# A change to a kernel

A Trainium2 kernel in raw Bass. Each change is traced through the code before it is run; then its result is given, and at the end why.

## The inputs

From the reference program:

~~~python
kernel_name = 'mk_xattn_ffn_d2_seqx_r8_a6c5c4'
~~~

The reference program's inputs, by name, type and shape:

~~~text
x: float32 [4, 256, 256]
ctx_2048: float32 [4, 256, 256]
itok_BxS_0_1023: int32 [4, 256]
mask_BxSxS2_ff0: float32 [4, 256, 256]
L0_xattn_wq: float32 [256, 256]
L0_xattn_bq: float32 [256]
L0_xattn_wk: float32 [256, 256]
L0_xattn_bk: float32 [256]
L0_xattn_wv: float32 [256, 256]
L0_xattn_bv: float32 [256]
L0_xattn_wo: float32 [256, 256]
L0_xattn_bo: float32 [256]
L0_ffn_Wg: float32 [8, 256, 256]
L0_ffn_Wu: float32 [8, 256, 256]
L0_ffn_Wd: float32 [8, 256, 256]
L0_ffn_Wr: float32 [256, 8]
L0_ffn_temperature: float32 [1]
L1_xattn_W_kvc: float32 [256, 64]
L1_xattn_W_dq: float32 [256, 96]
L1_xattn_W_uq: float32 [96, 2048]
L1_xattn_W_qr: float32 [96, 1024]
L1_xattn_W_uk: float32 [64, 2048]
L1_xattn_W_kr: float32 [64, 64]
L1_xattn_W_uv: float32 [64, 2048]
L1_xattn_W_o: float32 [2048, 256]
L1_ffn_ln1_w: float32 [256]
L1_ffn_ln2_w: float32 [256]
L1_ffn_Wq: float32 [256, 4096]
L1_ffn_Wk: float32 [256, 512]
L1_ffn_Wv: float32 [256, 512]
L1_ffn_Wo: float32 [4096, 256]
L1_ffn_Wr: float32 [256, 32]
L1_ffn_expert_bias: float32 [32]
L1_ffn_Wg: float32 [32, 256, 128]
L1_ffn_Wu: float32 [32, 256, 128]
L1_ffn_Wd: float32 [32, 128, 256]
L1_ffn_Wsg: float32 [256, 128]
L1_ffn_Wsu: float32 [256, 128]
L1_ffn_Wsd: float32 [128, 256]
~~~

## The kernel

This version passes the check below. Parts that the changes do not touch are left out, as marked.

~~~python
import math
from contextlib import ExitStack
import concourse.bass as bass
from concourse import mybir
F32 = mybir.dt.float32
F32R = mybir.dt.float32r
BF16 = mybir.dt.bfloat16
I32 = mybir.dt.int32
ALU = mybir.AluOpType
ACT = mybir.ActivationFunctionType
AX_X = mybir.AxisListType.X
P = 128
B, S, D = 4, 256, 256
# ... lines 14 to 24 left out
    def sem(self, name):
        handle = self.stage_ctx.enter_context(self.nc.semaphore(name))
        self.stage_sems.append(handle)
        return handle
# ... lines 29 to 45 left out
def wait_from_one(eng, sem, value):
    if not isinstance(value, int) or value > 0:
# ... lines 48 to 53 left out
class Group:
    def __init__(self, n, outer, inner):
        self.n, self.outer, self.inner = n, outer, inner
def pipelined(eng, outer, inner, begin, step, finish):
    begin(Group(0, 0, 0))
    with eng.Fori(0, outer - 1) as o:
        with eng.Fori(0, inner - 1) as i:
            step(Group(o * inner + i, o, i), Group(o * inner + i + 1, o, i + 1), False)
        step(Group(o * inner + inner - 1, o, inner - 1), Group(o * inner + inner, o + 1, 0), True)
    last = outer - 1
    with eng.Fori(0, inner - 1) as i:
        step(Group(last * inner + i, last, i), Group(last * inner + i + 1, last, i + 1), False)
    finish(Group(outer * inner - 1, last, inner - 1))
class Norm:
    def __init__(self, env, tag, mem, rms_weight=None, dst=None):
# ... lines 69 to 113 left out
    def tensor_transpose(self, pe, banks):
        for b in range(B):
# ... lines 116 to 119 left out
            for k in range(KD):
                for t in range(2):
                    last = pe.transpose(bank[:, k, t, :], self.xn[:, 2 * b + t, k * P:(k + 1) * P], self.e.ident[:])
            last.then_inc(self.s_tr, 1)
    def scalar_hi(self, act, banks, hi):
        for b in range(B):
            act.wait_ge(self.s_tr, b + 1)
            act.activation(hi[:, :, b * S:(b + 1) * S], banks[b % 2][:].rearrange("p (k q) -> p k q", k=KD),
                           ACT.Copy).then_inc(self.s_hi, 1)
# ... lines 129 to 160 left out
def quantised_attention(env):
    nc, dram, x = env.nc, env.dram, env.x
    bank = env.bank
    with ExitStack() as mem:
        sb = lambda n, s, d=F32: env.sb(f"qa_{n}", s, d, mem)
        sem = lambda n: env.sem(f"qa_{n}")
# ... lines 167 to 180 left out
        with ExitStack() as prep:
# ... lines 182 to 210 left out
            def _(act):
                act.wait_ge(s_in, 64)
                act.activation(wkv_hi[:], wkvT[:], ACT.Copy).then_inc(s_hi, 1)
                act.activation(c_hi[:], ctxT[:], ACT.Copy).then_inc(s_hi, 1)
                act.wait_ge(s_rows, 1)
                act.activation(w_rows[:].rearrange("p w d -> p (w d)"), bank[0][:], ACT.Copy).then_inc(s_rowc, 1)
                act.wait_ge(s_wTp, 1)
                act.activation(wT[:].rearrange("p w k d -> p (w k d)"), bank[1][:].bitcast(BF16),
                               ACT.Copy).then_inc(s_wT, 1)
                for n in range(2):
                    act.wait_ge(s_xTp, n + 1)
                    act.activation(xqT[:, :, n * 512:(n + 1) * 512],
                                   bank[n][:].bitcast(BF16).rearrange("p (k q) -> p k q", k=KD), ACT.Copy).then_inc(s_xT, 1)
            @block.vector
            def _(dve):
                dve.wait_ge(s_in, 64)
                wquant.run(dve, wq_wo[:])
                for i in range(4):
                    dve.tensor_scalar(diag[:, i, :], env.ident[:], wquant.scale[:, i:i + 1], None, ALU.mult).then_inc(s_diag, 1)
# ... lines 230 to 242 left out
                dve.tensor_tensor(q_tok[:], q_tok[:], bias_rows[:, 0, :].unsqueeze(1).broadcast_to([P, NT, D]),
# ... lines 244 to 275 left out
        with ExitStack() as loop:
# ... lines 277 to 283 left out
            pT = sl("pT", [P, 2, HG0, S])
            oT = sl("oT", [P, S])
            s_zero = sem("zeros_ready")
            s_dh, s_dl, s_v = sem("parts_hi_ready"), sem("parts_lo_ready"), sem("values_ready")
            s_T, s_Ta, s_Tv = sem("qk_T_in_psum"), sem("q_and_low_keys_copied"), sem("high_keys_copied")
# ... lines 289 to 298 left out
            twice = lambda v: v.unsqueeze(2).broadcast_to([P, HG0, 2, HD0])
            def pT_view(u):
                return pT[:, :, 2 * (u // 2):2 * (u // 2) + 2, (u % 2) * P:(u % 2 + 1) * P]
# ... lines 302 to 315 left out
            def _(act):
                act.wait_ge(s_mask, 16)
                act.wait_ge(s_zero, 2)
                with act.Fori(0, B) as b:
                    with act.Fori(0, NG0) as g:
                        it = b * NG0 + g
                        for t in range(2):
                            act.activation(qd[:, t, :, 0:2, :], twice(slices(q_tok, b, g, t)), ACT.Copy).then_inc(s_dh, 1)
                            act.activation(kd[:, t, :, 0::2, :], twice(slices(kv_tok, b, g, t)), ACT.Copy).then_inc(s_dh, 1)
                        act.wait_ge(s_T, 2 * it + 1)
                        act.activation(kT[0:64, :, 0, :], bank[0][0:64, :].rearrange("p (a n) -> p a n", a=2),
                                       ACT.Copy).then_inc(s_Ta, 1)
                        act.wait_ge(s_T, 2 * it + 2)
                        act.activation(qT[:].rearrange("p a n -> p (a n)"), bank[1][:], ACT.Copy).then_inc(s_Ta, 1)
                        for u in range(4):
# ... lines 331 to 334 left out
                            if u == 2:
                                act.wait_ge(s_pT, 4 * it + 1)
                                act.activation(pT_view(0), pT_bank(0), ACT.Copy).then_inc(s_pTa, 1)
                        act.wait_ge(s_pT, 4 * it + 3)
                        act.activation(pT_view(2), pT_bank(2), ACT.Copy).then_inc(s_pTa, 1)
            @block.vector
            def _(dve):
# ... lines 342 to 344 left out
                with dve.Fori(0, B) as b:
                    with dve.Fori(0, NG0) as g:
# ... lines 347 to 353 left out
                        dve.wait_ge(s_T, 2 * it + 1)
                        dve.tensor_copy(kT[64:P, :, 1, :], bank[0][64:P, :].rearrange("p (a n) -> p a n", a=2)).then_inc(s_Tv, 1)
                        for u in range(4):
                            dve.wait_ge(s_s, 4 * it + u + 1)
                            row = mask[:].rearrange("p t n -> p (t n)")[:, bass.ds(b * 2 * S + (u % 2) * S, S)]
                            dve.scalar_tensor_tensor(prob[:, u], bank[4 + u][:].rearrange("p (j n) -> p j n", j=2), 0.25,
                                                     row.unsqueeze(1).broadcast_to([P, 2, S]),
# ... lines 361 to 374 left out
                        for t in range(2):
                            o4 = bank[2][:, t * P:(t + 1) * P].rearrange("p (a j d) -> p a j d", a=2, j=2)
                            inv = rinv[:, t::2, :].unsqueeze(3).broadcast_to([P, 2, 2, HD0])
# ... lines 378 to 381 left out
            def _(pe):
                with pe.Fori(0, B * NG0) as it:
                    for n, src in ((0, kd), (1, qd)):
                        pe.wait_ge(s_dl, 4 * it + 4)
                        for p in range(2):
                            for t in range(2):
                                last = pe.transpose(bank[n][:, p * S + t * P:p * S + (t + 1) * P],
                                                    src[:, t, 2 * p:2 * p + 2, :, :].rearrange("p h a d -> p (h a d)").bitcast(F32),
                                                    env.ident[:])
                        last.then_inc(s_T, 1)
# ... lines 392 to 397 left out
                    for u in range(4):
# ... lines 399 to 403 left out
                        for k in range(2):
                            for j in range(2):
                                last = pe.transpose(pT_bank(u)[:, k, j, :], prob[:, u, j, k * P:(k + 1) * P], env.ident[:])
                        last.then_inc(s_pT, 1)
                    pe.wait_ge(s_v, 2 * it + 2)
                    for p in range(2):
                        pe.wait_ge(s_pTa, 2 * it + p + 1)
                        pe.wait_ge(s_pTv, 2 * it + p + 1)
                        for k in range(2):
                            last = pe.matmul(bank[p][:], vp[:, k].rearrange("p h d -> p (h d)"),
                                             pT[:, k, 2 * p:2 * p + 2, :].rearrange("p h n -> p (h n)"),
# ... lines 415 to 417 left out
                    for t in range(2):
                        last = pe.transpose(bank[2][:, t * P:(t + 1) * P], oT[:, tokens(t)], env.ident[:])
                    last.then_inc(s_oT, 1)
        with ExitStack() as fin:
# ... lines 422 to 424 left out
            s_oTp, s_oT2, s_y, s_ys, s_add = (sem(n) for n in (
# ... lines 426 to 428 left out
            def _(act):
                for n in range(2):
                    act.wait_ge(s_oTp, n + 1)
                    act.activation(oqT[:, :, n * 512:(n + 1) * 512],
                                   bank[n][:].bitcast(BF16).rearrange("p (k q) -> p k q", k=KD), ACT.Copy).then_inc(s_oT2, 1)
            @block.gpsimd
            def _(pool):
                pool.tensor_tensor(x[:], x[:], bias_rows[:, 3, :].unsqueeze(1).broadcast_to([P, NT, D]),
                                   ALU.add).then_inc(s_add, 1)
            @block.vector
            def _(dve):
                oquant.run(dve, o_tok[:])
                for t in range(NT):
                    dve.wait_ge(s_y, t // 2 * 2 + 2)
# ... lines 443 to 449 left out
            def _(pe):
                pe.wait_ge(oquant.ready, 1)
                turn_rows(pe, oquant, s_oTp)
                for t in range(NT):
# ... lines 454 to 456 left out
                    last.then_inc(s_y, 1)
# ... lines 458 to 460 left out
I = 128
# ... lines 462 to 464 left out
def experts(env, tag, layer):
# ... lines 466 to 471 left out
    with ExitStack() as mem:
        sb = lambda n, s, d=F32: env.sb(f"{tag}_{n}", s, d, mem)
        sem = lambda n: env.sem(f"{tag}_{n}")
# ... lines 475 to 503 left out
        s_const, s_wr, s_stage = sem("const_loaded"), sem("wr_split"), [sem(f"stage_loaded{j}") for j in range(2)]
# ... lines 505 to 521 left out
        def _(sp):
            sp.dma_start(wr[:], dram[f"{tag}_wr"]).then_inc(s_const, 16)
            sp.dma_start(rt_bias[:], dram[f"{tag}_route"]).then_inc(s_const, 16)
            if layer:
                sp.dma_start(rms_w[:], dram["ln2_rows"]).then_inc(s_const, 16)
            else:
                sp.dma_start(before[:], dram["before"]).then_inc(s_const, 16)
            sp.dma_start(sel[:], dram["sel"]).then_inc(s_const, 16)
# ... lines 530 to 542 left out
        def _(pool):
            if layer:
                pool.wait_ge(s_const, n_const)
# ... lines 546 to 562 left out
        def _(act):
            if layer:
                norm.scalar_stats(act)
            act.wait_ge(s_const, n_const)
            act.activation(wr_hi[:], wr[:], ACT.Copy).then_inc(s_wr, 1)
            def hi_half(u, j, it, n):
# ... lines 569 to 571 left out
                act.activation(w_hi[j][:], stage[j][:], ACT.Copy).then_inc(s_hi, 1)
# ... lines 573 to 575 left out
            for c in range(NC):
                act.wait_ge(s_lg, c + 1)
                act.activation(logitT[:, c * CH:(c + 1) * CH], [WB, X7][c][0:32, :], ACT.Copy).then_inc(s_lgc, 1)
# ... lines 579 to 588 left out
            def unit(n):
# ... lines 590 to 594 left out
                act.activation(act_hi[c][:], act_f[:], ACT.Copy).then_inc(s_ahi, 1)
            run_units(act, unit, hi_half, LOOPS, UNITS)
        @block.vector
        def _(dve):
            if layer:
                dve.wait_ge(s_const, n_const)
# ... lines 601 to 610 left out
            row = lambda v, n: v.unsqueeze(2).broadcast_to([P, NT, n])
            if layer == 0:
                inh, e8 = score[:, :, 0:E], [P, NT, E, E]
                by_j = lambda v: v.unsqueeze(2).broadcast_to(e8)
                by_e = lambda v: v.unsqueeze(3).broadcast_to(e8)
                dve.wait_ge(s_const, n_const)
# ... lines 617 to 633 left out
                link(dve.tensor_tensor(pairs[:], pairs[:], before[:].unsqueeze(1).broadcast_to(e8), ALU.mult))
# ... lines 635 to 650 left out
            else:
                dve.wait_ge(s_sc, 1)
                link(dve.tensor_tensor(wrest[:, :, 0:E], score[:], rt_bias[:].unsqueeze(1).broadcast_to([P, NT, E]),
# ... lines 654 to 701 left out
        def _(pe):
# ... lines 703 to 713 left out
            for t in range(NT):
                last = pe.transpose(GATE[:, t * 32:(t + 1) * 32], logitT[:, tokens(t)], env.ident[0:32, 0:32])
# ... lines 716 to 755 left out
            with pe.Fori(0, LOOPS) as it:
                for j in range(2):
# ... lines 758 to 760 left out
                    nxt = (of(it, 1) if j == 0 else of(it + 1, 0))
                    up_part(u + 1, 0, 1 - j, 2 * u + 2, nxt)
# ... lines 763 to 789 left out
HG = 4
NG = H1 // HG
FW = KVC + RD
def latent_attention(env):
    nc, dram, x = env.nc, env.dram, env.x
    with ExitStack() as mem:
        sb = lambda n, s, d=F32: env.sb(f"la_{n}", s, d, mem)
        sem = lambda n: env.sem(f"la_{n}")
        bank = env.bank
# ... lines 799 to 810 left out
        s_val, s_qcp, s_qch, s_qcl = (sem(n) for n in ("vals_ready", "q_cT_in_psum", "q_cT_hi_ready", "q_cT_lo_ready"))
# ... lines 812 to 816 left out
        s_q, s_qc, s_rot, s_roped = sem("q_in_psum"), sem("q_copied"), sem("q_rotated"), sem("q_roped")
# ... lines 818 to 821 left out
        s_o, s_oh, s_ol = sem("oT_in_psum"), sem("oT_hi_ready"), sem("oT_lo_ready")
        s_y, s_add = sem("y_in_psum"), sem("residual_added")
        half = RD // 2
        SCALE = 1.0 / math.sqrt(HD1 + RD)
        with ExitStack() as prep:
# ... lines 827 to 853 left out
            def _(pool):
# ... lines 855 to 860 left out
                pool.wait_ge(s_val, 2)
            @block.scalar
            def _(act):
                act.wait_ge(s_in, n_in)
                act.activation(w_dq_hi[:], w_dq[:], ACT.Copy).then_inc(s_wdq, 1)
                act.activation(wa_hi[:, :, KVC:], qr[:], ACT.Copy, scale=SCALE).then_inc(s_qrh, 1)
                for c in range(2):
                    act.wait_ge(s_kvT, c + 1)
                    act.activation(kvcT[:, c * 512:(c + 1) * 512], kvT_bank[c][0:KVC, :], ACT.Copy).then_inc(s_kvTc, 1)
                for n in range(2):
                    act.wait_ge(s_key, n + 1)
                    act.activation(keys[:, 4 * n:4 * n + 4, :], bank[4 + n][:].rearrange("p (t f) -> p t f", t=4),
                                   ACT.Copy).then_inc(s_keyc, 1)
                act.wait_ge(s_keyc, 2)
                act.activation(vals[:, :, 0, :], keys[:, :, 0:KVC], ACT.Copy).then_inc(s_val, 1)
                for n in range(4):
                    act.wait_ge(s_wap, n + 1)
                    act.activation(wa_hi[:, 4 * n:4 * n + 4, 0:KVC],
                                   bank[6 + n % 2][0:QC, 0:4 * KVC].rearrange("p (h c) -> p h c", h=4),
                                   ACT.Copy, scale=SCALE).then_inc(s_wah, 1)
                for n in range(8):
                    act.wait_ge(s_cp, n + 1)
                    act.activation(c_hi[:, 2 * n:2 * n + 2, :], bank[6 + n % 2][:].rearrange("p (h d) -> p h d", h=2),
                                   ACT.Copy).then_inc(s_ch, 1)
                norm.scalar_hi(act, bank[0:2], h_hi)
                for n in range(2):
                    act.wait_ge(s_kTp, n + 1)
                    act.activation(kT_hi[:, n * 512:(n + 1) * 512], bank[4 + n][:], ACT.Copy).then_inc(s_kTh, 1)
                for c in range(2):
                    act.wait_ge(s_qcp, c + 1)
                    act.activation(qcT_hi[:, c * 512:(c + 1) * 512], bank[2 + c][0:QC, :], ACT.Copy).then_inc(s_qch, 1)
            @block.vector
            def _(dve):
# ... lines 894 to 914 left out
                for t in range(2):
                    cs = lambda v, lo, n: v[:, t, lo:lo + n].unsqueeze(1).broadcast_to([P, B, n])
                    last = dve.tensor_tensor(a4[:, :, t, :], k4[:, :, t, KVC:], cs(key_cos, 0, RD), ALU.mult)
                    dve.tensor_tensor(b4[:, :, t, 0:half], k4[:, :, t, KVC + half:], cs(key_sin, 0, half), ALU.mult)
                    last = dve.tensor_tensor(b4[:, :, t, half:], k4[:, :, t, KVC:KVC + half], cs(key_sin, half, half), ALU.mult)
                    last.then_inc(s_turn, 1)
                dve.wait_ge(s_val, 1)
                dve.tensor_tensor(vals[:, :, 1, :], keys[:, :, 0:KVC], vals[:, :, 0, :].bitcast(F32),
                                  ALU.subtract).then_inc(s_val, 1)
                dve.wait_ge(s_qrh, 1)
                dve.scalar_tensor_tensor(wa_lo[:, :, KVC:], qr[:], SCALE, wa_hi[:, :, KVC:].bitcast(F32),
                                         ALU.mult, ALU.subtract).then_inc(s_qrl, 1)
                for n in range(4):
                    dve.wait_ge(s_wah, n + 1)
                    dve.scalar_tensor_tensor(wa_lo[:, 4 * n:4 * n + 4, 0:KVC],
                                             bank[6 + n % 2][0:QC, 0:4 * KVC].rearrange("p (h c) -> p h c", h=4), SCALE,
# ... lines 931 to 947 left out
                dve.memset(credit[:, 0:1], 0.0).then_inc(s_ol, 1)
                dve.memset(credit[:, 1:2], 0.0).then_inc(s_add, 1)
            @block.tensor
            def _(pe):
# ... lines 952 to 982 left out
                for n in range(2):
                    for j in range(4):
                        last = pe.transpose(bank[4 + n][:, j * P:(j + 1) * P], keys[:, 4 * n + j, :], env.ident[:])
# ... lines 986 to 1008 left out
        oT_hi, oT_lo = sb("oT_hi", [P, HG, S], F32R), sb("oT_lo", [P, HG, S], F32R)
# ... lines 1010 to 1013 left out
        def pT_part(act, it, u):
            act.wait_ge(s_pT, 4 * it + u + 1)
            act.activation(pT_view(pT_hi, u), bank[2 + u % 2][:].rearrange("p (k j n) -> p k j n", k=2, j=2),
                           ACT.Copy).then_inc(s_pTh, 1)
        @block.gpsimd
        def _(pool):
            with pool.Fori(0, B) as b:
# ... lines 1021 to 1024 left out
                with pool.Fori(0, NG) as g:
                    it = b * NG + g
                    for t in range(2):
                        pool.wait_ge(s_rot, 6 * it + 3 * t + 3)
                        pool.tensor_tensor(q[:, t, :, KVC:], rot_a[:, t], rot_b[:, t], ALU.add).then_inc(s_roped, 1)
                    for u in range(4):
                        pool.wait_ge(s_inv, 4 * it + u + 1)
                        pool.tensor_tensor(prob[:, u], prob[:, u], rinv[:, u, :].unsqueeze(2).broadcast_to([P, 2, S]),
                                           ALU.mult).then_inc(s_prob, 1)
        @block.scalar
        def _(act):
            with act.Fori(0, B * NG) as it:
                for t in range(2):
                    act.wait_ge(s_q, 2 * it + t + 1)
                    act.activation(q[:, t], bank[t][:].rearrange("p (h f) -> p h f", h=HG), ACT.Copy).then_inc(s_qc, 1)
                for t in range(2):
                    act.wait_ge(s_qT, 2 * it + t + 1)
                    act.activation(qT_hi[:, t], bank[2 + t][:].rearrange("p (h n) -> p h n", h=HG),
                                   ACT.Copy).then_inc(s_qTh, 1)
# ... lines 1044 to 1052 left out
                for j in range(2):
                    act.wait_ge(s_o, 2 * it + j + 1)
                    act.activation(oT_hi[:, 2 * j:2 * j + 2, :], bank[j][:].rearrange("p (h n) -> p h n", h=2),
                                   ACT.Copy).then_inc(s_oh, 1)
        @block.vector
        def _(dve):
            with dve.Fori(0, B) as b:
                with dve.Fori(0, NG) as g:
                    it = b * NG + g
                    for t in range(2):
                        dve.wait_ge(s_qc, 2 * it + t + 1)
                        cs = lambda v, lo, n: v[:, t, lo:lo + n].unsqueeze(1).broadcast_to([P, HG, n])
                        dve.tensor_tensor(rot_a[:, t], q[:, t, :, KVC:], cs(key_cos, 0, RD), ALU.mult).then_inc(s_rot, 1)
                        dve.tensor_tensor(rot_b[:, t, :, 0:half], q[:, t, :, KVC + half:], cs(key_sin, 0, half),
                                          ALU.mult).then_inc(s_rot, 1)
                        dve.tensor_tensor(rot_b[:, t, :, half:], q[:, t, :, KVC:KVC + half], cs(key_sin, half, half),
                                          ALU.mult).then_inc(s_rot, 1)
# ... lines 1070 to 1089 left out
                    for j in range(2):
                        dve.wait_ge(s_oh, 2 * it + j + 1)
                        dve.tensor_tensor(oT_lo[:, 2 * j:2 * j + 2, :], bank[j][:].rearrange("p (h n) -> p h n", h=2),
                                          oT_hi[:, 2 * j:2 * j + 2, :].bitcast(F32), ALU.subtract).then_inc(s_ol, 1)
                    dve.wait_ge(s_y, it + 1)
# ... lines 1095 to 1099 left out
        def _(pe):
            with pe.Fori(0, B) as b:
                with pe.Fori(0, NG) as g:
# ... lines 1103 to 1105 left out
                    pe.wait_ge(s_ol, 2 * it + 1)
# ... lines 1107 to 1111 left out
                    for t in range(2):
                        pe.wait_ge(s_roped, 2 * it + t + 1)
                        for h in range(HG):
                            last = pe.transpose(bank[2 + t][:, h * P:(h + 1) * P], q[:, t, h, :], env.ident[:])
# ... lines 1116 to 1128 left out
                    for u in range(4):
# ... lines 1130 to 1133 left out
                        for k in range(2):
                            for j in range(2):
                                last = pe.transpose(view[:, k, j, :], prob[:, u, j, k * P:(k + 1) * P], env.ident[:])
# ... lines 1137 to 1145 left out
                    for t in range(2):
                        for h in range(HG):
                            if t == 0 and h % 2 == 0:
                                pe.wait_ge(s_ol, 2 * it + h // 2 + 2)
                            head = bass.ds(g * HG * D + h * D, D)
                            last = split3(pe, bank[4][:, t * D:(t + 1) * D], (oT_hi[:, h, tokens(t)], oT_lo[:, h, tokens(t)]),
                                          (c_hi[:].rearrange("p h d -> p (h d)")[:, head],
                                           c_lo[:].rearrange("p h d -> p (h d)")[:, head]), h == 0, h == HG - 1)
                    last.then_inc(s_y, 1)
NKV, REP, HD = 4, 8, 128
QKV = (REP + 2) * HD
NR = REP + 1
TURNS = [(), (0, 1), (2, 3), (4, 5), (6,), (7,)]
def grouped_attention(env):
    nc, dram, x = env.nc, env.dram, env.x
    SCALE = 1.0 / math.sqrt(HD)
    half = HD // 2
    bank = env.bank
    with ExitStack() as mem:
        sb = lambda n, s, d=F32: env.sb(f"ga_{n}", s, d, mem)
        sem = lambda n: env.sem(f"ga_{n}")
        h_hi, h_lo = sb("h_hi", [P, KD, TOK + S], F32R), sb("h_lo", [P, KD, TOK + S], F32R)
        with ExitStack() as prep:
            rms_w = env.sb("ga_rms_w", [P, D], F32, prep)
            layer_norm = Norm(env, "ga_ln", prep, dst=x)
            norm = Norm(env, "ga", prep, rms_w)
            s_w, s_keep = sem("norm_weight_loaded"), sem("input_kept")
            s_hi_again, s_lo_again = sem("first_batch_hi_again"), sem("first_batch_lo_again")
            block = prep.enter_context(nc.Block())
            @block.sync
            def _(sp):
                sp.dma_start(rms_w[:], dram["ln1_rows"]).then_inc(s_w, 16)
            @block.gpsimd
            def _(pool):
                pool.tensor_copy(env.x_in[:], x[:]).then_inc(s_keep, 1)
                layer_norm.gpsimd_rstd(pool)
                norm.gpsimd_rstd(pool)
            @block.scalar
            def _(act):
                act.wait_ge(layer_norm.s_xn, NT)
                norm.scalar_stats(act)
                norm.scalar_hi(act, bank[0:2], h_hi)
                act.wait_ge(norm.s_hi, 1)
                act.activation(h_hi[:, :, TOK:], h_hi[:, :, 0:S].bitcast(F32), ACT.Copy).then_inc(s_hi_again, 1)
                act.wait_ge(s_hi_again, 1)
            @block.vector
            def _(dve):
                layer_norm.vector_normalise(dve, s_keep)
                dve.wait_ge(s_w, 16)
                norm.vector_normalise(dve)
                norm.vector_lo(dve, bank[0:2], h_hi, h_lo)
                dve.wait_ge(norm.s_lo, B)
                dve.tensor_copy(h_lo[:, :, TOK:], h_lo[:, :, 0:S]).then_inc(s_lo_again, 1)
                dve.wait_ge(s_lo_again, 1)
            @block.tensor
            def _(pe):
                norm.tensor_transpose(pe, bank[0:2])
        cos, sin = sb("cos", [P, 2, HD]), sb("sin", [P, 2, HD])
        causal = sb("causal", [P, P], BF16)
        stage_w, stage_wo = sb("stage_w", [P, KD, QKV]), sb("stage_wo", [P, REP, D])
        w_hi, w_lo = sb("w_hi", [P, KD, QKV], F32R), sb("w_lo", [P, KD, QKV], F32R)
        wo_hi, wo_lo = sb("wo_hi", [P, REP, D], F32R), sb("wo_lo", [P, REP, D], F32R)
        hs_hi, hs_lo = sb("hs_hi", [P, KD, S], F32R), sb("hs_lo", [P, KD, S], F32R)
        qkv = sb("qkv", [P, 2, QKV])
        val = sb("val", [P, 2, HD])
        rot = sb("rot", [P, NR, HD])
        roped = sb("roped", [P, 2, NR, HD])
        T_hi, T_lo = sb("T_hi", [P, NR, S], F32R), sb("T_lo", [P, NR, S], F32R)
        prob = sb("prob", [P, REP, P + S])
        nmax, rsum, rinv = sb("nmax", [P, REP, 2]), sb("rsum", [P, REP, 2]), sb("rinv", [P, REP, 2])
        pT = sb("pT", [P, REP, S + P])
        oT_hi, oT_lo = sb("oT_hi", [P, REP, S], F32R), sb("oT_lo", [P, REP, S], F32R)
        s_const, s_stage, s_stwo = sem("constants_loaded"), sem("w_loaded"), sem("wo_loaded")
        s_whi, s_wlo = sem("w_hi_ready"), sem("w_lo_ready")
# ... lines 1220 to 1226 stand in the diff
        s_pT, s_pTc = sem("pT_in_psum"), sem("pT_copied")
        s_o, s_oh, s_ol = sem("oT_in_psum"), sem("oT_hi_ready"), sem("oT_lo_ready")
        s_y, s_add = sem("y_in_psum"), sem("residual_added")
        CHUNKS = [(1024, 256), (0, 512), (512, 512)]
        NCH = len(CHUNKS)
        TILE_COLS = ((0, slice(0, P)), (1, slice(P, P + S)))
        Y = bank[7]
        block = mem.enter_context(nc.Block())
        @block.sync
        def _(sp):
            for dst, name in ((cos, "ga_cos"), (sin, "ga_sin"), (causal, "causal")):
                sp.dma_start(dst[:], dram[name]).then_inc(s_const, 16)
            sp.dma_start(stage_w[:], dram["ga_w"][0]).then_inc(s_stage, 16)
            sp.dma_start(stage_wo[:], dram["ga_wo"][0]).then_inc(s_stwo, 16)
            with sp.Fori(0, NKV - 1) as g:
                sp.wait_ge(s_whi, NCH * g + NCH)
                sp.wait_ge(s_wlo, NCH * g + NCH)
                sp.dma_start(stage_w[:], dram["ga_w"][g + 1]).then_inc(s_stage, 16)
                sp.wait_ge(s_wohi, g + 1)
                sp.wait_ge(s_wolo, g + 1)
                sp.dma_start(stage_wo[:], dram["ga_wo"][g + 1]).then_inc(s_stwo, 16)
        @block.gpsimd
        def _(pool):
            def wo_low(g):
                pool.wait_ge(s_wohi, g + 1)
                pool.tensor_tensor(wo_lo[:], stage_wo[:], wo_hi[:].bitcast(F32), ALU.subtract).then_inc(s_wolo, 1)
            def normalise(n):
                for h in range(REP):
                    pool.wait_ge(s_inv, REP * n + h + 1)
                    for t, cols in TILE_COLS:
# ... lines 1257 to 1266 stand in the diff
        @block.scalar
        def _(act):
            def w_high(g):
                act.wait_ge(s_stage, 16 * g + 16)
                wait_from_one(act, s_q, 2 * NCH * B * g)
                for lo, w in CHUNKS:
                    act.activation(w_hi[:, :, lo:lo + w], stage_w[:, :, lo:lo + w], ACT.Copy).then_inc(s_whi, 1)
            def wo_high(g):
                act.wait_ge(s_stwo, 16 * g + 16)
                wait_from_one(act, s_y, B * g)
                act.activation(wo_hi[:], stage_wo[:], ACT.Copy).then_inc(s_wohi, 1)
            def project(n, m):
                t, (lo, w) = m // NCH, CHUNKS[m % NCH]
                act.wait_ge(s_q, 2 * NCH * n + m + 1)
                if m == 0:
                    wait_from_one(act, s_val, n)
                act.activation(qkv[:, t, lo:lo + w], bank[m % 2][:, 0:w], ACT.Copy).then_inc(s_qc, 1)
            def pT_copy(n, h):
                act.wait_ge(s_pT, REP * n + h + 1)
                act.activation(pT[:, h, :], bank[2 + h % 2][:, 0:S + P], ACT.Copy).then_inc(s_pTc, 1)
# ... lines 1287 to 1300 stand in the diff
                    act.wait_ge(s_max, 2 * (REP * n + h) + 2)
                    for t, cols in TILE_COLS:
                        act.activation(prob[:, h, cols], bank[4 + h % 4][:, t * S:t * S + (t + 1) * P], ACT.Exp,
                                       bias=nmax[:, h, t:t + 1], accum_out=rsum[:, h, t:t + 1]).then_inc(s_exp, 1)
            def begin(first):
                w_high(0)
                for m in range(2 * NCH):
                    project(0, m)
                wo_high(0)
                turned(0)
                exps(0)
            def step(cur, nxt, edge):
                if edge:
                    w_high(nxt.outer)
                for m in range(2 * NCH):
                    project(nxt.n, m)
                    for h in TURNS[m]:
                        pT_copy(cur.n, h)
                outputs(cur.n)
                turned(nxt.n)
                exps(nxt.n)
                if edge:
                    wo_high(nxt.outer)
            def finish(last):
                for h in range(REP):
                    pT_copy(last.n, h)
                outputs(last.n)
            pipelined(act, NKV, B, begin, step, finish)
        @block.vector
        def _(dve):
            def w_low(g):
                for n, (lo, w) in enumerate(CHUNKS):
                    dve.wait_ge(s_whi, NCH * g + n + 1)
                    dve.tensor_tensor(w_lo[:, :, lo:lo + w], stage_w[:, :, lo:lo + w], w_hi[:, :, lo:lo + w].bitcast(F32),
                                      ALU.subtract).then_inc(s_wlo, 1)
            def batch_slot(n, b):
                wait_from_one(dve, s_q, 2 * NCH * n)
                dve.tensor_copy(hs_hi[:], h_hi[:, :, bass.ds(b * S, S)]).then_inc(s_hs, 1)
                dve.tensor_copy(hs_lo[:], h_lo[:, :, bass.ds(b * S, S)]).then_inc(s_hs, 1)
            def rope(n):
                for t in range(2):
                    dve.wait_ge(s_qc, 2 * NCH * n + NCH * t + NCH)
                    q3 = qkv[:, t, 0:NR * HD].rearrange("p (h f) -> p h f", h=NR)
                    cs = lambda v, lo, w: v[:, t, lo:lo + w].unsqueeze(1).broadcast_to([P, NR, w])
# ... lines 1345 to 1366 stand in the diff
                def inverse(h):
                    dve.wait_ge(s_exp, 2 * (REP * n + h) + 2)
                    dve.reciprocal(rinv[:, h, :], rsum[:, h, :]).then_inc(s_inv, 1)
                for h in range(REP):
                    dve.wait_ge(s_s, REP * n + h + 1)
                    for t in range(2):
                        dve.tensor_reduce(nmax[:, h, t:t + 1], bank[4 + h % 4][:, t * S:t * S + (t + 1) * P], AX_X,
                                          ALU.max, negate=True).then_inc(s_max, 1)
                    if h >= 2:
                        inverse(h - 2)
                inverse(REP - 2)
                inverse(REP - 1)
            def keep_values(n):
                wait_from_one(dve, s_o, 4 * n)
                dve.tensor_copy(val[:], qkv[:, :, NR * HD:]).then_inc(s_val, 1)
            def residual(n, b):
                dve.wait_ge(s_y, n + 1)
                rows2 = x[:, bass.ds(2 * b, 2), :]
                dve.tensor_tensor(rows2, Y[:].rearrange("p (t d) -> p t d", t=2), rows2, ALU.add).then_inc(s_add, 1)
            def begin(first):
                dve.wait_ge(s_const, 48)
                batch_slot(0, 0)
                w_low(0)
                rope(0)
                keep_values(0)
                batch_slot(1, 1)
                turned_low(0)
                maxima(0)
            def step(cur, nxt, edge):
# ... lines 1396 to 1405 stand in the diff
                outputs_low(last.n)
                residual(last.n, last.inner)
            pipelined(dve, NKV, B, begin, step, finish)
            dve.wait_ge(s_add, B * NKV)
        @block.tensor
        def _(pe):
            def project(nxt, m):
                n = nxt.n
                t, (lo, w) = m // NCH, CHUNKS[m % NCH]
                if m == 0:
                    pe.wait_ge(s_hs, 2 * n + 2)
                if m < NCH:
                    pe.wait_ge(s_wlo, NCH * nxt.outer + m + 1)
                if m >= 2:
                    pe.wait_ge(s_qc, 2 * NCH * n + m - 1)
                for k in range(KD):
                    last = split3(pe, bank[m % 2][:, 0:w], (hs_hi[:, k, tokens(t)], hs_lo[:, k, tokens(t)]),
                                  (w_hi[:, k, lo:lo + w], w_lo[:, k, lo:lo + w]), k == 0, k == KD - 1)
                last.then_inc(s_q, 1)
            def turn_probs(n, h):
                pe.wait_ge(s_prob, 2 * (REP * n + h) + 2)
                if h >= 2:
                    pe.wait_ge(s_pTc, REP * n + h - 1)
                for to, src in ((0, 0), (P, P), (S, S)):
                    last = pe.transpose(bank[2 + h % 2][:, to:to + P], prob[:, h, src:src + P], env.ident[:])
                last.then_inc(s_pT, 1)
            def attend(n):
# ... lines 1433 to 1466 stand in the diff
                        wait_from_one(pe, s_add, n)
                    if h >= 4:
                        pe.wait_ge(s_exp, 2 * (REP * n + h - 4) + 2)
                    pe.wait_ge(s_Tl, 5 * n + 2 + h // 2)
                    for t in range(2):
                        out = bank[4 + h % 4][:, t * S:(t + 1) * S]
                        split3(pe, out, (T_hi[:, h, tokens(t)], T_lo[:, h, tokens(t)]),
                               (T_hi[:, REP, :], T_lo[:, REP, :]), True, False)
                        last = pe.matmul(out[:, t * P:(t + 1) * P], env.ident_bf[:], causal[:], start=False, stop=True,
                                         skip_group_check=True)
                    last.then_inc(s_s, 1)
            def begin(first):
# ... lines 1479 to 1485 stand in the diff
                    project(nxt, m)
                    for h in TURNS[m]:
# ... lines 1488 to 1503 stand in the diff
        env = Env(nc, ctx, dram)
        env.x = env.sb("x", [P, NT, D])
        env.x_in = env.sb("x_in", [P, NT, D])
        env.ident, env.ident_bf = env.sb("ident", [P, P]), env.sb("ident_bf", [P, P], BF16)
        env.minus_half = env.sb("minus_half", [P, NT])
        env.bank = [ctx.enter_context(nc.psum_tensor(f"bank{i}", [P, 512], F32)) for i in range(8)]
        s_in, s_out, s_half = env.sem("inputs_loaded"), env.sem("out_stored"), env.sem("minus_half_ready")
        with nc.Block() as block:
            @block.sync
            def _(sp):
                sp.dma_start(env.x[:], dram["x"]).then_inc(s_in, 16)
                sp.dma_start(env.ident[:], dram["ident"]).then_inc(s_in, 16)
                sp.dma_start(env.ident_bf[:], dram["ident_bf"]).then_inc(s_in, 16)
                sp.wait_ge(s_in, 48)
            @block.gpsimd
            def _(pool):
                pool.memset(env.minus_half[:], -0.5).then_inc(s_half, 1)
                pool.wait_ge(s_half, 1)
        if "A" in stages:
            env.stage(lambda: quantised_attention(env))
        if "B" in stages:
            env.stage(lambda: experts(env, "f0", 0))
        if "C" in stages:
            env.stage(lambda: latent_attention(env))
        if "D" in stages:
            env.stage(lambda: grouped_attention(env))
        if "E" in stages:
            env.stage(lambda: experts(env, "f1", 1))
        with nc.Block() as block:
            @block.sync
            def _(sp):
                sp.dma_start(out, env.x[:]).then_inc(s_out, 16)
                sp.wait_ge(s_out, 16)
def rows(v, n=128):
    import numpy as np
    return np.broadcast_to(v, (n,) + v.shape)
def layout(i):
    import numpy as np
    bf = mybir.dt.np(BF16)
    c = lambda a: np.ascontiguousarray(a)
    tok = lambda a: c(a.reshape(NT, P, -1).transpose(1, 0, 2))
    kmaj = lambda w: w.reshape(KD, P, -1).transpose(1, 0, 2)
    d = {}
    d["x"] = tok(i["x"])
    d["ident"] = np.eye(P, dtype=np.float32)
    d["ident_bf"] = np.eye(P).astype(bf)
    def unit_weights(g, u, w):
        return np.concatenate([kmaj(g).reshape(P, -1), kmaj(u).reshape(P, -1), w], axis=1)
    g, u, w = i["L0_ffn_Wg"], i["L0_ffn_Wu"], i["L0_ffn_Wd"]
    d["f0_weights"] = c(np.stack([unit_weights(g[e][:, f], u[e][:, f], w[e][f]) for e in range(8)
                                  for f in (slice(0, 128), slice(128, 256))]))
    g, u, w = i["L1_ffn_Wg"], i["L1_ffn_Wu"], i["L1_ffn_Wd"]
    d["f1_weights"] = c(np.stack([unit_weights(g[e], u[e], w[e]) for e in range(32)]
                                 + [unit_weights(i["L1_ffn_Wsg"], i["L1_ffn_Wsu"], i["L1_ffn_Wsd"])]))
    for tag, r in (("f0", i["L0_ffn_Wr"]), ("f1", i["L1_ffn_Wr"])):
        pad = np.zeros((P, KD, P), np.float32)
        pad[:, :, :r.shape[1]] = kmaj(r)
        d[f"{tag}_wr"] = pad
    d["f0_route"] = c(np.broadcast_to(i["L0_ffn_temperature"], (P, 32)))
    d["f1_route"] = c(rows(i["L1_ffn_expert_bias"]))
    d["ln2_rows"] = c(rows(i["L1_ffn_ln2_w"]))
    d["before"] = c(rows(np.tril(np.ones((8, 8), np.float32), -1)))
    sel = np.zeros((3, RW, RW, P), np.float32)
    for e in range(RW):
        sel[:, e, e, :] = 1
    d["sel"] = sel.reshape(3 * RW, RW * P).astype(bf)
    d["wq_wo"] = c(np.concatenate([i[f"L0_xattn_w{n}"].reshape(2, P, D) for n in "qo"]).transpose(1, 0, 2))
    d["wkvT"] = c(np.concatenate([kmaj(i[f"L0_xattn_w{n}"].T) for n in "kv"], axis=2))
    d["l0_bias"] = c(rows(np.stack([i[f"L0_xattn_b{n}"] for n in "qkvo"])))
    d["mask"] = tok(i["mask_BxSxS2_ff0"])
    d["ctxT"] = c(i["ctx_2048"].reshape(TOK, KD, P).transpose(2, 1, 0))
# ... lines 1575 to 1587 left out
    wq = kmaj(i["L1_ffn_Wq"]).reshape(P, KD, NKV, REP * HD)
    wk, wv = (kmaj(i[f"L1_ffn_W{n}"]).reshape(P, KD, NKV, HD) for n in "kv")
    d["ga_w"] = c(np.concatenate([wq, wk, wv], axis=3).transpose(2, 0, 1, 3))
    d["ga_wo"] = c(i["L1_ffn_Wo"].reshape(NKV, REP, HD, D).transpose(0, 2, 1, 3))
    d["ln1_rows"] = c(rows(i["L1_ffn_ln1_w"]))
    d["ga_cos"], d["ga_sin"] = rotary(HD)
    d["causal"] = np.where(np.tril(np.ones((P, P), bool)), 0.0, NEG).astype(bf)
    return d
def rotary(width):
    import numpy as np
    half = width // 2
    freq = (np.float32(1.0) / np.float32(10000.0) ** (np.arange(half, dtype=np.float32) / np.float32(half)))
# ... lines 1600 to 1602 left out
    cos, sin = np.cos(ang.astype(np.float64)), np.sin(ang.astype(np.float64))
    return lay(cos, cos), lay(-sin, sin)
# ... lines 1605 to 1617 left out
~~~

## The check

Each version is built for the chip and then run in the instruction-level simulator with its race detector on. The run must end, and the outputs must be finite and agree with the reference within bounds. A version can fail by a data race, a semaphore race, a deadlock, NaN or inf, wrong values, a read of memory that it has not written, or a refusal by the build. The simulator fills memory that was never written with NaN and refuses most reads of bytes that still belong to an earlier tile. The race detector takes semaphore waits and drains, with what follows from them, as order. Queue order serves between TensorE's matmuls and transposes, except in the row-tile case below; on another engine it does not order a compute instruction's write after an earlier compute instruction's read, whatever the distance. It also counts as data races, when nothing orders them, two engines on one PSUM bank and 32-partition quadrant, reads included; two matmuls from different row tiles of one tiling mode into one bank and quadrant; and two Pool instructions in which different Q7 cores both read or both write the same 16 partitions, the cores being counted from each operand's start partition. A wait on an engine's compute instruction covers its earlier compute instructions. Most reads of SBUF or PSUM bytes last written under another tensor's name are refused, padding included.

## Change 1, to the kernel above

~~~diff
--- before.py
+++ after.py
@@ -1220,7 +1220,7 @@
         s_wohi, s_wolo = sem("wo_hi_ready"), sem("wo_lo_ready")
         s_hs = sem("batch_slot_ready")
         s_q, s_qc, s_rot, s_rope = sem("qkv_in_psum"), sem("qkv_copied"), sem("qkv_rotated"), sem("qkv_roped")
-        s_val = sem("values_ready")
+        s_val, s_prot = sem("values_ready"), sem("qkv_upper_rotated")
         s_T, s_Th, s_Tl = sem("T_in_psum"), sem("T_hi_ready"), sem("T_lo_ready")
         s_s, s_max, s_exp, s_inv, s_prob = (sem(n) for n in (
             "scores_in_psum", "max_ready", "exp_ready", "row_inverse_ready", "prob_ready"))
@@ -1257,10 +1257,21 @@
                         pool.tensor_tensor(prob[:, h, cols], prob[:, h, cols],
                                            rinv[:, h, t:t + 1].broadcast_to([P, cols.stop - cols.start]),
                                            ALU.mult).then_inc(s_prob, 1)
+            def rotate(n):
+                for t in range(2):
+                    pool.wait_ge(s_qc, 2 * NCH * n + NCH * t + NCH)
+                    if t or not isinstance(n, int):
+                        pool.wait_ge(s_rope, 2 * n + t)
+                    pool.tensor_tensor(rot[:, :, half:], qkv[:, t, 0:NR * HD].rearrange("p (h f) -> p h f", h=NR)[:, :, 0:half],
+                                       sin[:, t, half:].unsqueeze(1).broadcast_to([P, NR, half]),
+                                       ALU.mult).then_inc(s_prot, 1)
             def step(cur, nxt, edge):
+                rotate(nxt.n)
                 normalise(nxt.n)
                 if edge:
                     wo_low(nxt.outer)
+            pool.wait_ge(s_const, 48)
+            rotate(0)
             wo_low(0)
             normalise(0)
             pipelined(pool, NKV, B, lambda first: None, step, lambda last: None)
@@ -1287,14 +1298,14 @@
             def outputs(n):
                 for p in range(4):
                     act.wait_ge(s_o, 4 * n + p + 1)
-                    act.activation(oT_hi[:, 2 * p:2 * p + 2, :], bank[p % 2][:].rearrange("p (h n) -> p h n", h=2),
+                    act.activation(oT_hi[:, 2 * p:2 * p + 2, :], bank[p][:].rearrange("p (h n) -> p h n", h=2),
                                    ACT.Copy).then_inc(s_oh, 1)
             def turned(n):
                 act.wait_ge(s_T, 5 * n + 1)
-                act.activation(T_hi[:, REP, :], bank[2][:, 0:S], ACT.Copy).then_inc(s_Th, 1)
+                act.activation(T_hi[:, REP, :], bank[0][:, 0:S], ACT.Copy).then_inc(s_Th, 1)
                 for i in range(4):
                     act.wait_ge(s_T, 5 * n + i + 2)
-                    act.activation(T_hi[:, 2 * i:2 * i + 2, :], bank[3 - i % 2][:].rearrange("p (h n) -> p h n", h=2),
+                    act.activation(T_hi[:, 2 * i:2 * i + 2, :], bank[1 - i % 2][:].rearrange("p (h n) -> p h n", h=2),
                                    ACT.Copy, scale=SCALE).then_inc(s_Th, 1)
             def exps(n):
                 for h in range(REP):
@@ -1345,22 +1356,22 @@
                     dve.tensor_tensor(roped[:, t], q3, cs(cos, 0, HD), ALU.mult).then_inc(s_rot, 1)
                     wait_from_one(dve, s_rope, 2 * n + t)
                     dve.tensor_tensor(rot[:, :, 0:half], q3[:, :, half:], cs(sin, 0, half), ALU.mult).then_inc(s_rot, 1)
-                    dve.tensor_tensor(rot[:, :, half:], q3[:, :, 0:half], cs(sin, half, half), ALU.mult).then_inc(s_rot, 1)
-                    dve.wait_ge(s_rot, 6 * n + 3 * t + 3)
+                    dve.wait_ge(s_rot, 4 * n + 2 * t + 2)
+                    dve.wait_ge(s_prot, 2 * n + t + 1)
                     dve.tensor_tensor(roped[:, t], roped[:, t], rot[:], ALU.add).then_inc(s_rope, 1)
             def outputs_low(n):
                 for p in range(4):
                     dve.wait_ge(s_oh, 4 * n + p + 1)
-                    dve.tensor_tensor(oT_lo[:, 2 * p:2 * p + 2, :], bank[p % 2][:].rearrange("p (h n) -> p h n", h=2),
+                    dve.tensor_tensor(oT_lo[:, 2 * p:2 * p + 2, :], bank[p][:].rearrange("p (h n) -> p h n", h=2),
                                       oT_hi[:, 2 * p:2 * p + 2, :].bitcast(F32), ALU.subtract).then_inc(s_ol, 1)
             def turned_low(n):
                 dve.wait_ge(s_Th, 5 * n + 1)
-                dve.tensor_tensor(T_lo[:, REP, :], bank[2][:, 0:S], T_hi[:, REP, :].bitcast(F32),
+                dve.tensor_tensor(T_lo[:, REP, :], bank[0][:, 0:S], T_hi[:, REP, :].bitcast(F32),
                                   ALU.subtract).then_inc(s_Tl, 1)
                 for i in range(4):
                     dve.wait_ge(s_Th, 5 * n + i + 2)
                     dve.scalar_tensor_tensor(T_lo[:, 2 * i:2 * i + 2, :],
-                                             bank[3 - i % 2][:].rearrange("p (h n) -> p h n", h=2), SCALE,
+                                             bank[1 - i % 2][:].rearrange("p (h n) -> p h n", h=2), SCALE,
                                              T_hi[:, 2 * i:2 * i + 2, :].bitcast(F32),
                                              ALU.mult, ALU.subtract).then_inc(s_Tl, 1)
             def maxima(n):
@@ -1396,10 +1407,10 @@
                 if edge:
                     w_low(nxt.outer)
                 rope(nxt.n)
-                batch_slot(nxt.n + 1, nxt.inner + 1)
                 outputs_low(cur.n)
                 keep_values(nxt.n)
                 turned_low(nxt.n)
+                batch_slot(nxt.n + 1, nxt.inner + 1)
                 residual(cur.n, cur.inner)
                 maxima(nxt.n)
             def finish(last):
@@ -1433,34 +1444,32 @@
                 pe.wait_ge(s_val, n + 1)
                 for p in range(4):
                     pe.wait_ge(s_pTc, REP * n + 2 * p + 2)
-                    if p >= 2:
-                        pe.wait_ge(s_ol, 4 * n + p - 1)
-                    o3 = bank[p % 2][:].rearrange("p (h n) -> p h n", h=2)
-                    pe.matmul(bank[p % 2][:], val[:, 0, :], pT[:, 2 * p:2 * p + 2, 0:S],
+                    o3 = bank[p][:].rearrange("p (h n) -> p h n", h=2)
+                    pe.matmul(bank[p][:], val[:, 0, :], pT[:, 2 * p:2 * p + 2, 0:S],
                               start=True, stop=False, skip_group_check=True)
                     pe.matmul(o3[:, :, P:], val[:, 1, :], pT[:, 2 * p:2 * p + 2, S:],
                               start=False, stop=True, skip_group_check=True).then_inc(s_o, 1)
-            def turn_heads(n):
+            def turn_key(n):
                 for t in range(2):
                     pe.wait_ge(s_rope, 2 * n + t + 1)
-                    last = pe.transpose(bank[2][:, t * P:(t + 1) * P], roped[:, t, REP, :], env.ident[:])
+                    last = pe.transpose(bank[0][:, t * P:(t + 1) * P], roped[:, t, REP, :], env.ident[:])
                 last.then_inc(s_T, 1)
-                for i in range(4):
-                    if i >= 1:
-                        pe.wait_ge(s_Tl, 5 * n + i)
-                    for j in range(2):
-                        for t in range(2):
-                            last = pe.transpose(bank[3 - i % 2][:, j * S + t * P:j * S + (t + 1) * P],
-                                                roped[:, t, 2 * i + j, :], env.ident[:])
-                    last.then_inc(s_T, 1)
-            def output(n):
-                for t in range(2):
-                    for h in range(REP):
-                        if t == 0 and h % 2 == 0:
-                            pe.wait_ge(s_ol, 4 * n + h // 2 + 1)
+            def turn_heads(n, i):
+                if i >= 1:
+                    pe.wait_ge(s_Tl, 5 * n + i)
+                for j in range(2):
+                    for t in range(2):
+                        last = pe.transpose(bank[1 - i % 2][:, j * S + t * P:j * S + (t + 1) * P],
+                                            roped[:, t, 2 * i + j, :], env.ident[:])
+                last.then_inc(s_T, 1)
+            def output(n, i):
+                pe.wait_ge(s_ol, 4 * n + i + 1)
+                for h in (2 * i, 2 * i + 1):
+                    for t in range(2):
                         last = split3(pe, Y[:, t * D:(t + 1) * D], (oT_hi[:, h, tokens(t)], oT_lo[:, h, tokens(t)]),
                                       (wo_hi[:, h, :], wo_lo[:, h, :]), h == 0, h == REP - 1)
-                last.then_inc(s_y, 1)
+                if i == 3:
+                    last.then_inc(s_y, 1)
             def scores(n):
                 for h in range(REP):
                     if h == 3:
@@ -1479,7 +1488,10 @@
                 pe.wait_ge(s_const, 48)
                 for m in range(2 * NCH):
                     project(first, m)
-                turn_heads(0)
+                pe.wait_ge(s_qc, 2 * NCH)
+                turn_key(0)
+                for i in range(4):
+                    turn_heads(0, i)
                 scores(0)
             def step(cur, nxt, edge):
                 for m in range(2 * NCH):
@@ -1488,16 +1500,20 @@
                         turn_probs(cur.n, h)
                 pe.wait_ge(s_qc, 2 * NCH * nxt.n + 2 * NCH)
                 attend(cur.n)
-                turn_heads(nxt.n)
+                pe.wait_ge(s_ol, 4 * cur.n + 2)
+                turn_key(nxt.n)
                 pe.wait_ge(s_wolo, cur.outer + 1)
-                output(cur.n)
+                for i in range(4):
+                    turn_heads(nxt.n, i)
+                    output(cur.n, i)
                 scores(nxt.n)
             def finish(last):
                 for h in range(REP):
                     turn_probs(last.n, h)
                 attend(last.n)
                 pe.wait_ge(s_wolo, NKV)
-                output(last.n)
+                for i in range(4):
+                    output(last.n, i)
             pipelined(pe, NKV, B, begin, step, finish)
 def program(nc, dram, out, stages=("A", "B", "C", "D", "E")):
     with ExitStack() as ctx:
~~~

### Trace

1. The hunks in order.
 - New semaphore `s_prot`.
 - Pool gains `rotate(n)`, writing `rot[:, :, half:]`, called before `normalise`; Pool also gains a wait on `s_const`.
 - ACT: `outputs` reads `bank[p]` instead of `bank[p % 2]`; `turned` reads banks 0 and 1 instead of 2 and 3.
 - DVE: `rope` loses its upper-half product, its `s_rot` count becomes `4 * n + 2 * t + 2`, and it waits on `s_prot`. `outputs_low` and `turned_low` move banks likewise.
 - DVE `step`: `batch_slot` moves behind `turned_low`.
 - PE: `attend` uses banks 0..3 and loses `pe.wait_ge(s_ol, 4 * n + p - 1)`. `turn_heads` is split into `turn_key` and `turn_heads(n, i)`. `output(n, i)` puts h outside and t inside.
 - PE `begin`, `step` and `finish` are re-sequenced, with new waits on `s_qc` and `s_ol`.

2. Pool `rotate`. Operands are SBUF only, legal for Pool. Is `rot`'s upper half overwritten before the previous add has read it? For n=0, t=0 there is no earlier reader. For t=1 the wait is `s_rope >= 1`, the t=0 add. For n=5, t=0 it is `s_rope >= 10`, the last add of n=4. The add waits `s_prot >= 2n+t+1` beside its `s_rot` count, so both halves are written before it reads. `qkv` is read after `s_qc >= 6n+3t+3`. ACT overwrites it only after `s_val >= n`, which `keep_values` raises behind `rope`'s add, itself behind `s_prot`. `sin` is covered by `pool.wait_ge(s_const, 48)`. Closed.

3. DVE counts. Each t gives two `s_rot` increments (the `roped` product and the lower-half product), so n=0 waits for 2 then 4, and n=15 waits for 62 then 64. These match. Does Pool's new order make a cycle? `rotate(nxt)` needs `s_qc` of nxt. ACT's copies for nxt follow PE projections, which of Pool's work need only results issued by Pool earlier, `normalise(cur)` among them. No cycle.

4. Banks 0 and 1 in `turn_key` and `turn_heads`. `pe.wait_ge(s_ol, 4 * cur.n + 2)` means `outputs_low` p=0 and p=1 are done, and each of those waited on ACT's `s_oh`, so both readers of banks 0 and 1 are finished. i=0 writes bank 1. i=1 writes bank 0 after `s_Tl >= 5n+1`, the key. i=2 writes bank 1 after 5n+2, and i=3 bank 0 after 5n+3. In `begin`, `pe.wait_ge(s_qc, 2 * NCH)` frees banks 0 and 1. The next projection m=0 writes bank 0: `scores` at h=7 has waited for `s_Tl >= 5n+5`, so the readers of i=2 and i=3 are done, even in the first step, where `batch_slot(1, 1)` came early. Closed.

5. Moved `batch_slot`. It needs `s_q >= 6(nxt.n+1)`, which is the finished projection of nxt, so `hs_hi` and `hs_lo` are free. The next projection waits `s_hs >= 2n+2`. PE reaches `scores(nxt)` without that slot, so the move makes no cycle.

6. `attend` in a middle step, cur=4, nxt=5. Banks 2 and 3 were the `turn_probs` banks: h even in bank 2, h odd in bank 3. p=2 writes bank 2, whose last transpose was h=6. The wait in the loop is `s_pTc >= 8*4+6 = 38`, covering copies h=0..5 only. Does ACT's copy of h=6 still read bank 2? PE waited `s_qc >= 36` first (6*5+6). ACT's 36th copy is `project(5, 5)`, issued after `TURNS[4] = (6,)` copied h=6. A wait on an engine's compute instruction covers its earlier compute instructions, so the h=6 copy is done. p=3 writes bank 3 after `s_pTc >= 40`, which includes h=7. The step is ordered.

7. `attend` in `finish`, last.n=15. No projection runs here and no `s_qc` wait stands before `attend`. PE runs `turn_probs(15, 0..7)`: h=7 waits `s_pTc >= 120+6 = 126`, so copies 0..5 are done. Then come `s_val >= 16`; p=0 with `s_pTc >= 122`; p=1 with 124; and p=2 with 126. ACT's `pT_copy(15, 6)` is the 127th increment. It reads `bank[2 + h % 2][:, 0:S + P]` with h=6, bank 2.
 p=2 issues `pe.matmul(bank[2][:], ...)`, writing all of bank 2. Does anything else bring 127 to PE? `s_prob` for h=7 comes from Pool, fed by DVE and by exps that ACT issued before `finish`; none follows the h=6 copy. `s_val` is older. The `s_o` increments leave PE and return nothing before p=2. Nothing orders the read with the write. Queue order on PE covers its own transposes, not ACT's read. In the old code `attend` used banks 0 and 1, so 126 was enough for the data of heads 4 and 5; now it also has to guard bank 2. This is a data race, and a bank conflict on all quadrants. The Trainium skill's PSUM page states that two engines on one bank and quadrant collide without arbitration.

8. `output(n, i)`. Bank 7 holds two column halves, t=0 and t=1. The new order for i=0 is h=0 t=0 with `h == 0` as start, h=0 t=1 also with start, then h=1 t=0 without. The Trainium skill's PSUM page says that a starting matmul clears written-bits over the whole bank on its quadrants. The t=1 start therefore clears the t=0 columns' bits, and the first product of h=1 t=0 overwrites the head-0 sum. t=1 keeps its sum, while t=0 loses head 0 in every group. The old order finished t=0 before t=1 started, so it was sound. Result: finite wrong values on half the rows. The body of `split3` is left out, but its last two arguments are used as start and stop throughout.

9. Banks 2 and 3 after `attend`. The next step's `turn_probs(nxt, 0)` writes bank 2; `output(cur, 3)` waited `s_ol >= 4n+4`, so the readers of p=2 and p=3 are done. Y is written only after the earlier residual, since `scores` waited `s_add` at h=3. The order is sound.

10. Weighing. Two faults remain. Step 8 loses a head's contribution and would show in the final comparison. Step 7 leaves bank 2 unordered between PE and ACT in `finish`, on every schedule, because no wait covers copy 6. The race detector would report that during the run, ahead of the output comparison. The forecast is a data race, with wrong values as the second possibility.

Verdict before the run: it fails with a data race (chance of passing: 2 in 100).

### Result

The version failed with a data race.

~~~text
PsumBankConflict: PSUM bank conflict (core 0): Activation READ(bank2) and the earlier PE WRITE(bank2) both use PSUM bank 2, partitions 0-31, and nothing orders them: the earlier instruction is PE instruction #6231 and engine Activation is only synchronized with PE instructions through #6222.
Prior Instruction I-5516 :  PE Matmult out=[dt.float32@bank2_set+128:[[512, 128], [256, 2], [1, 128]]] in=[dt.float32@ga_pT_set+1792:[[3072, 128], [384, 2], [1, 128]], dt.float32@ga_val_set+128:[[256, 128], [1, 128]]] start_tensor_calc=False stop_tensor_calc=True tile_size=(128, 128) tile_position=(0, 0)  update:S[ga_oT_in_psum]++1
Current Instruction I-3465 : ACT Activation wait:S[ga_pT_in_psum]>=127 out=[dt.float32@ga_pT_set+2304:[[3072, 128], [1, 384]]] in=[dt.float32@bank2_set:[[512, 128], [1, 384]], 0, 1, 0] func=ActivationFunctionType.Copy  update:S[ga_pT_copied]++1
~~~

## Trying a fix

Step 7 names it: for n=15, Activation's 127th-copy read (pT offset 2304, h=6) and PE's p=2 Matmult share bank2; the wait stops at 126. The pairs from p=2 must await all eight copies. Step 8's start order in bank 7 is mended too.

~~~diff
--- before.py
+++ after.py
@@ -1444,5 +1444,5 @@
                 pe.wait_ge(s_val, n + 1)
                 for p in range(4):
-                    pe.wait_ge(s_pTc, REP * n + 2 * p + 2)
+                    pe.wait_ge(s_pTc, REP * n + (2 * p + 2 if p < 2 else REP))
                     o3 = bank[p][:].rearrange("p (h n) -> p h n", h=2)
                     pe.matmul(bank[p][:], val[:, 0, :], pT[:, 2 * p:2 * p + 2, 0:S],
@@ -1465,6 +1465,8 @@
             def output(n, i):
                 pe.wait_ge(s_ol, 4 * n + i + 1)
-                for h in (2 * i, 2 * i + 1):
-                    for t in range(2):
+                parts = [(0, 2 * i), (0, 2 * i + 1)]
+                if i == 3:
+                    parts += [(1, h) for h in range(REP)]
+                for t, h in parts:
                         last = split3(pe, Y[:, t * D:(t + 1) * D], (oT_hi[:, h, tokens(t)], oT_lo[:, h, tokens(t)]),
                                       (wo_hi[:, h, :], wo_lo[:, h, :]), h == 0, h == REP - 1)
~~~

At n=15 the count becomes 128, so both readers' copies precede the writes to banks 2 and 3. ACT makes those copies before `outputs`, so the wait closes no cycle. Token half 0 still interleaves with `turn_heads`; half 1 starts only after half 0 is complete, and `s_y` still rises once per group. The left-out body of `split3` and a further hidden fault are the remaining risks, both judged small. Chance of passing: 88 in 100.

The patched version passed the check.

The run confirms that the reported conflict is gone and the outputs agree, in the simulator and not on a chip. The bank 7 hunk was not run alone, and its need rests on the left-out `split3`. The patch cures both but adds order: "must await all eight copies" is too strong, since p=2 needs only 127. It gives up p=2 ahead of copy h=7, and the interleaving of half t=1 with `turn_heads`.

## Why change 1 failed

Two engines on one bank and quadrant need an order: the check counts it, and the Trainium skill's PSUM page gives the collision. Before the change `attend` wrote only banks 0 and 1, so the same wait sufficed; in `step`, `s_qc` protects bank 2. A start clears the written-bits of the whole bank on its quadrants, so while each half has its own start, one half must be complete before the other starts, as in the old order. A start on the first matmul into the bank alone would let the halves interleave, since their columns are disjoint. A chip would be harmed too: the copy could collide, or read attention output in place of probabilities (not run).

The trace in hindsight. The forecast was right, and step 7 decided it. Step 6 holds by the code: `s_qc >= 36` follows the copy of h=6.

Step 8's second fault, the start flag of h=0, t=1 clearing the bits of t=0, was not run by itself. It rested on the unseen body of `split3`. The patched version does not have it, since `output` runs all heads of t=0 before the first of t=1.

To carry over. When a matmul output moves into banks that another engine is still copying from, check that the wait before each write covers the last copy out of that bank, separately in the loop body and in the drain after it, where a wait from the loop may be missing.
